# A change to a kernel

A Trainium2 kernel in raw Bass. Each change is traced through the code before it is run; then its result is given, and at the end why.

## The inputs

The reference program's inputs, by name, type and shape:

~~~text
L0_attn_x: float32 [2, 1024, 128]
L0_attn_time_decay: float32 [128, 1]
L0_attn_time_first: float32 [128, 1]
L0_attn_time_mix: float32 [1, 1, 128]
L0_attn_Wk: float32 [128, 128]
L0_attn_Wv: float32 [128, 128]
L0_attn_Wr: float32 [128, 128]
L0_attn_Wo: float32 [128, 128]
L0_ffn_gate_W: float32 [128, 8]
L0_ffn_gate_b: float32 [8]
L0_ffn_W1: float32 [8, 128, 256]
L0_ffn_b1: float32 [8, 256]
L0_ffn_W2: float32 [8, 256, 128]
L0_ffn_b2: float32 [8, 128]
L0_ffn_ln_gamma: float32 [128]
L0_ffn_ln_beta: float32 [128]
~~~

## The kernel

This version passes the check below. Parts that the changes do not touch are left out, as marked.

~~~python
import math
from contextlib import ExitStack
import concourse.bass as bass
from concourse import mybir
ALU = mybir.AluOpType
ACT = mybir.ActivationFunctionType
AXX = mybir.AxisListType.X
F32 = mybir.dt.float32
BF16 = mybir.dt.bfloat16
I32 = mybir.dt.int32
P = 128
LN_EPS = 1e-5
K_MAX = 60.0
EXP_MAX = math.exp(K_MAX)
WK_EPS = 1e-9
ALPHA = 0.5
CHUNK = 512
TPC = CHUNK // P
STARTS = dict(
    stats_x={0: 4.20, 1: 5.51, 2: 8.67, 3: 9.98},
    shift_x={0: 7.09, 1: 8.55, 2: 12.17, 3: 13.14},
    params={0: 12.29},
# ... lines 23 to 69 left out
AUX = 8
A_MEAN, A_VAR, A_RSTD, A_G0, A_G1, A_POS1, A_POS2, A_TOK = range(AUX)
def build_program(nc, x, time_decay, time_first, time_mix, wk, wv, wr, wo,
                  gate_w, gate_b, w1, b1, w2, b2, ln_gamma, ln_beta, out):
    B, T, C = x.shape
    E, _, H = w1.shape
    TOKENS = B * T
    NT = TOKENS // P
    NQ = TOKENS // CHUNK
    QPB = T // CHUNK
    HC = H // P
    SLOT_TILES = NT + E - 1
    BIN_TILES = NT + 1
    BIN = BIN_TILES * P
    NO_TILE = E * BIN_TILES
    SLOTS = (NO_TILE + 1) * P
    ROW1 = C + AUX
    ROW2 = C + ROW1
    STAGED = 6
    ROWS_AHEAD = 5
    FILL = 1 << 20
    assert C == P and T % CHUNK == 0 and H == HC * P
    xt_dram = x.rearrange("b t c -> (b t) c").rearrange("(n p) c -> p n c", p=P)
    out_rows = out.rearrange("b t c -> (b t) c")
    out_tiles = out_rows.rearrange("(n p) c -> p n c", p=P)
    sorted1 = nc.dram_tensor("sorted1", (SLOTS, ROW1), F32, kind="Internal").ap()
    sorted2 = nc.dram_tensor("sorted2", (SLOTS, ROW2), F32, kind="Internal").ap()
    with ExitStack() as ctx:
        def sb(name, shape, dt=F32):
            return ctx.enter_context(nc.sbuf_tensor(name, shape, dt))
        def sem(name):
            return ctx.enter_context(nc.semaphore(name))
        bank = [ctx.enter_context(nc.psum_tensor(f"bank{i}", [P, 512], F32)) for i in range(8)]
# ... lines 103 to 128 left out
        before = sb("before", [P, P], BF16)
# ... lines 130 to 138 left out
        fill = sb("fill", [P, ROW2])
        rows2 = sb("rows2", [P, SLOT_TILES, ROW2])
        rows3 = sb("rows3", [P, SLOT_TILES, ROW2])
        taken = {"rows2": 0, "rows3": 0}
        def over(name, a, b):
            at = taken[name]
            taken[name] += a * b
            assert taken[name] <= SLOT_TILES * ROW2
            flat_rows = (rows2 if name == "rows2" else rows3)[:].rearrange("p s w -> p (s w)")
            return flat_rows[:, at:at + a * b].rearrange("p (a b) -> p a b", b=b)
# ... lines 149 to 182 left out
        count_i = sb("count_i", [1, 2, E], I32)
# ... lines 184 to 198 left out
        mv2 = sb("mv2", [P, 2, SLOT_TILES, 2])
        sd = sb("sd", [P, 2, SLOT_TILES])
        rs2 = sb("rs2", [P, 2, SLOT_TILES])
        shift = sb("shift", [P, SLOT_TILES])
        ln_eps = sb("ln_eps", [P, 1])
        s_w1d = sem("w1_staged")
        s_w1s = [sem(f"w1_staged{i}") for i in range(STAGED)]
        LOADS = 8
        CONSTS = 16
# ... lines 208 to 220 left out
        s_fill = sem("fill_ready")
        s_filled = [sem("sorted1_filled"), sem("sorted2_filled")]
# ... lines 223 to 278 left out
        s_cn = sem("counts")
# ... lines 280 to 282 left out
        s_in2 = [sem(f"rows2_in{i}") for i in range(LOADS)]
# ... lines 284 to 286 left out
        s_out = sem("out_rows")
# ... lines 288 to 290 left out
        s_hps = sem("h_psum")
        s_h = sem("h")
        s_eps = sem("expert_psum")
        s_row = sem("row2_written")
        s_res = sem("residual_sum")
        s_st2 = [sem("inner_stats"), sem("outer_stats")]
        s_mv2 = [sem("inner_moments"), sem("outer_moments")]
        s_sd = [sem("inner_deviation"), sem("outer_deviation")]
        s_rs2 = [sem("inner_rstd"), sem("outer_rstd")]
        s_tg = sem("times_gamma")
        s_zz = sem("inner_norm")
        s_shift = sem("outer_shift")
        s_yy = sem("outer_norm")
        psX = bank[0][:, 0:CHUNK]
        psT = [bank[0], bank[1]]
        psK, psV, psR = (bank[i][:, 0:CHUNK] for i in (2, 3, 4))
        psO = [bank[5], bank[1]]
        psO_late = [bank[1][:, 0:2 * P], bank[0][:, 0:2 * P]]
        psX1_late = [bank[6][:, 0:2 * P], bank[3][:, 0:2 * P]]
        psX1 = bank[6][:, 0:CHUNK]
        psG = bank[7][:, 0:NT * E]
        psP = bank[7][:, NT * E:NT * E + NT * 2 * E]
        psN = bank[2][:, 0:2 * E]
        psH = [bank[2], bank[3]]
        psE = [bank[5], bank[6]]
        filler = (fill[:, C:], fill[:])
        sorted_rows = (sorted1, sorted2)
        block = ctx.enter_context(nc.Block())
        def pair(s):
            if s % 2 == 1:
                return slice(s - 1, s + 1)
            return slice(s, s + 1) if s == SLOT_TILES - 1 else None
        def pairs(s):
            return s // 2 + 1
        def tile_pipeline(stages):
            todo = [(s + lag, -lag, n, s, do) for n, (lag, do) in enumerate(stages) for s in range(SLOT_TILES)]
            for *_, s, do in sorted(todo, key=lambda t: t[:3]):
                do(s)
        def values(engine, ap, high):
            return nc.values_load_multi_w_load_instructions(
                ap, engines=[engine], min_val=0, max_val=high,
                skip_runtime_bounds_check_because="counts of tokens and of tiles, cut off on the chip")[1]
        def tiles_of(q):
            return slice(q * TPC, (q + 1) * TPC)
        def pipeline(stages):
            todo = [(at, q, do) for name, do in stages.items() for q, at in STARTS[name].items()]
            for _, q, do in sorted(todo, key=lambda t: t[:2]):
                do(q)
        @block.sync
        def _(sp):
            def load_x(q):
                sp.dma_start(xin[:, q * TPC:(q + 1) * TPC, :],
                             xt_dram[:, q * TPC:(q + 1) * TPC, :]).then_inc(s_x[q], 16)
# ... lines 344 to 347 left out
            sp.dma_start(gw[:], gate_w).then_inc(s_gate, 16)
            sp.dma_start(gb[:], gate_b[None, :].to_broadcast([P, E])).then_inc(s_gate, 16)
            sp.dma_start(b2_rows[:], b2).then_inc(s_b2, 16)
            for q in range(2, NQ):
# ... lines 352 to 354 left out
            sp.dma_start(w2_all[:], w2.rearrange("e (j p) d -> p (e j) d", p=P)).then_inc(s_w2, 16)
            sp.dma_start(gamma[:], ln_gamma[None, :].to_broadcast([P, C])).then_inc(s_norm, 16)
            sp.dma_start(beta[:], ln_beta[None, :].to_broadcast([P, C])).then_inc(s_norm, 16)
            for q in range(NQ):
                sp.wait_ge(s_x1, TPC * (q + 1))
# ... lines 360 to 362 left out
            for i in range(3):
                sp.dma_start(b2_split[i:i + 1, :].rearrange("a (e d) -> a e d", e=E), b2_part[:, i, :]).then_inc(s_b2r, 16)
            sp.wait_ge(s_fill, 2)
            for r in range(2):
                sp.dma_start(sorted_rows[r][NO_TILE * P:, :], filler[r]).then_inc(s_filled[r], 16)
            def fill_tails(r, some):
                n = values(mybir.EngineType.SP, count_i[0:1, r, some], TOKENS)
                for e in range(E)[some]:
                    sp.dma_start(sorted_rows[r][bass.ds(n[e - some.start] + e * BIN, P), :], filler[r]).then_inc(s_filled[r], 16)
            w1f = w1_all[:].rearrange("p e h -> p (e h)")
            def stage_w1(s, e):
                n = SLOT_TILES + s
                sp.wait_ge(s_h, n - STAGED + 1)
                sp.dma_start(w1s[:, n % STAGED, :], w1f[:, bass.ds(e * (H + HC), H + HC)]).then_inc(s_w1s[n % STAGED], 16)
            def load_row(r, s, tile, dst, s_in):
                if s >= LOADS:
                    sp.wait_ge(s_in[s % LOADS], 16 * (s // LOADS))
                if s == 0:
                    sp.wait_ge(s_filled[r], 16 * (E + 1))
                    sp.wait_ge((s_sc1, s_sc2)[r], 16 * (NT, SLOT_TILES)[r])
                sp.dma_start(dst, sorted_rows[r][bass.ds(tile * P, P), :]).then_inc(s_in[s % LOADS], 16)
            sp.wait_ge(s_cn, 1)
            fill_tails(0, slice(0, E // 2))
            sp.wait_ge(s_eid, 1)
            for s in range(SLOT_TILES):
                tile = values(mybir.EngineType.SP, tid[0:1, 0, s:s + 1], NO_TILE)
                load_row(0, s, tile[0], rows2[:, s, C:], s_in2)
            fill_tails(1, slice(0, E))
            sp.wait_ge(s_eid, 2)
            tile = values(mybir.EngineType.SP, tid[0:1, 1, :], NO_TILE)
            expert = values(mybir.EngineType.SP, eid[0:1, 1, :], E - 1)
            for s in range(STAGED):
                stage_w1(s, expert[s])
            for s in range(SLOT_TILES + ROWS_AHEAD):
                if s < SLOT_TILES:
                    load_row(1, s, tile[s], rows3[:, s, :], s_in3)
                if ROWS_AHEAD <= s < SLOT_TILES - STAGED + ROWS_AHEAD:
                    stage_w1(s - ROWS_AHEAD + STAGED, expert[s - ROWS_AHEAD + STAGED])
            sp.wait_ge(s_out, 16 * SLOT_TILES)
        @block.gpsimd
        def _(pool):
# ... lines 404 to 406 left out
            g.memset(minus_half[:], -0.5).then_inc(s_const, 1)
            pool.wait_ge(s_const, 2)
            g.affine_select(out=ident[:], in_=ident[:], compare_op=ALU.not_equal, fill=1.0, base=0,
                            pattern=[[-1, P]], channel_multiplier=1).then_inc(s_ident, 1)
            g.affine_select(out=before[:], in_=before[:], compare_op=ALU.is_ge, fill=1.0, base=0,
                            pattern=[[-1, P]], channel_multiplier=1).then_inc(s_const, 1)
            pool.wait_ge(s_ident, 1)
            g.tensor_scalar(centering[:], ident[:], 0.5, -0.5 / C, ALU.mult, ALU.add).then_inc(s_wo, 1)
            g.memset(xprev[:, :, 0:1], 0.0).then_inc(s_const, 1)
            g.memset(sum_kv[:, :, 0:1], 0.0).then_inc(s_const, 1)
            g.memset(ln_eps[:], LN_EPS).then_inc(s_const, 1)
            g.memset(ones_b[:], 1.0).then_inc(s_const, 1)
            g.memset(ones_row[:], 1.0).then_inc(s_const, 1)
            g.memset(spin[:], 1.0).then_inc(s_const, 1)
            g.memset(all_ones[:], 1.0).then_inc(s_const, 1)
            g.memset(keep_e[:], 1.0).then_inc(s_const, 1)
            pool.wait_ge(s_const, 12)
            g.memset(keep_e[:, 0:1], 0.0).then_inc(s_const, 1)
            g.iota(expert_no[:], pattern=[[1, E]], base=0, channel_multiplier=0,
                   allow_small_or_imprecise_dtypes=True).then_inc(s_const, 1)
            g.iota(bin_start[:], pattern=[[0, TPC], [0, 2], [BIN, E]], base=0, channel_multiplier=0,
                   allow_small_or_imprecise_dtypes=True).then_inc(s_const, 1)
            g.iota(slot_tile[:], pattern=[[1, SLOT_TILES], [0, E]], base=0, channel_multiplier=0,
                   allow_small_or_imprecise_dtypes=True).then_inc(s_const, 1)
            g.iota(rows1[:, :, C + A_TOK:C + A_TOK + 1].bitcast(I32), pattern=[[P, NT], [1, 1]], base=0,
                   channel_multiplier=1).then_inc(s_const, 1)
            g.memset(fill[:], 0.0).then_inc(s_fill, 1)
            pool.wait_ge(s_fill, 1)
            g.memset(fill[:, 2 * C + A_POS2:2 * C + A_TOK + 1].bitcast(I32), FILL).then_inc(s_fill, 1)
            rstd_out = (rs[:, 0, :], rs[:, 1, :], rows1[:, :, C + A_RSTD])
            def power(n, q, t):
                pool.wait_ge(s_ve[n], q + 1)
                g.tensor_tensor(rstd_out[n][:, t], veps[:, n, t], minus_half[:, t], ALU.pow).then_inc(s_rs[n], 1)
            def rstd_x(q):
                t = tiles_of(q)
                pool.wait_ge(s_mv, q + 1)
                g.tensor_scalar(veps[:, 0, t], mv[:, t, 1], LN_EPS, None, ALU.add).then_inc(s_ve[0], 1)
                power(0, q, t)
                if q == NQ - 1:
                    split_b2()
            def rstd_of_squares(n, q):
                t = tiles_of(q)
                pool.wait_ge(s_sq[n - 1], q + 1)
                g.tensor_scalar(veps[:, n, t], ssq[:, n - 1, t], 1.0 / C, LN_EPS, ALU.mult, ALU.add).then_inc(s_ve[n], 1)
                power(n, q, t)
            def split_b2():
                pool.wait_ge(s_b2, 16)
                g.tensor_copy(b2_part[:, 0, :], b2_rows[:]).then_inc(s_b2s, 1)
                pool.wait_ge(s_b2s, 1)
                g.tensor_tensor(b2_rows[:], b2_rows[:], b2_part[:, 0, :], ALU.subtract).then_inc(s_b2s, 1)
                pool.wait_ge(s_b2s, 2)
                g.tensor_copy(b2_part[:, 1, :], b2_rows[:]).then_inc(s_b2s, 1)
                pool.wait_ge(s_b2s, 3)
                g.tensor_tensor(b2_rows[:], b2_rows[:], b2_part[:, 1, :], ALU.subtract).then_inc(s_b2s, 1)
                pool.wait_ge(s_b2s, 4)
                g.tensor_copy(b2_part[:, 2, :], b2_rows[:]).then_inc(s_b2s, 1)
            def gate_kv(q):
                c = q % 2
                pool.wait_ge(s_wkv, q + 1)
                pool.wait_ge(s_sg, q + 1)
                if q >= 2:
                    pool.wait_ge(s_rw, q - 1)
                g.tensor_tensor(gkv[:, c], sg[:, c], wkv[:, c], ALU.mult).then_inc(s_gkv, 1)
            def gated(q):
                c = q % 2
                pool.wait_ge(s_gkv, q + 1)
                pool.wait_ge(s_rec, q + 1)
                if q >= 2:
                    pool.wait_ge(s_ops, TPC * (q - 1))
                g.tensor_tensor(rw[:, c], gkv[:, c], rec[:, c], ALU.mult).then_inc(s_rw, 1)
            def scatter1(q, part):
                i = q * TPC + part
                pool.wait_ge(s_pos, q + 1)
                pool.wait_ge(s_gates, q + 1)
                pool.wait_ge(s_mm, q + 1)
                at = C + A_POS1
                g.indirect_dma_start(sorted1, bass.IndirectOffsetOnAxis(ap=rows1[:, i, at:at + 1].bitcast(I32), axis=0),
                                     rows1[:, i, :], None).then_inc(s_sc1, 16)
            pipeline(dict(rstd_x=rstd_x, gate_kv=gate_kv, gated_p=gated,
                          rstd_o=lambda q: rstd_of_squares(1, q), rstd_x1=lambda q: rstd_of_squares(2, q),
                          scatter_0=lambda q: scatter1(q, 0), scatter_1=lambda q: scatter1(q, 1),
                          scatter_2=lambda q: scatter1(q, 2), scatter_3=lambda q: scatter1(q, 3)))
            for s in range(SLOT_TILES):
                pool.wait_ge(s_row, s + 1)
                at = 2 * C + A_POS2
                g.indirect_dma_start(sorted2, bass.IndirectOffsetOnAxis(ap=rows2[:, s, at:at + 1].bitcast(I32), axis=0),
                                     rows2[:, s, :], None, bounds_check=SLOTS - 1, oob_is_err=False).then_inc(s_sc2, 16)
            pool.wait_ge(s_out_x1, 16 * NQ)
            for s in range(SLOT_TILES):
                pool.wait_ge(s_yy, s + 1)
                at = 2 * C + A_TOK
                g.indirect_dma_start(out_rows, bass.IndirectOffsetOnAxis(ap=rows3[:, s, at:at + 1].bitcast(I32), axis=0),
                                     rows3[:, s, 0:C], None, bounds_check=TOKENS - 1, oob_is_err=False,
                                     compute_op=ALU.add).then_inc(s_out, 16)
        @block.scalar
        def _(act):
            a = nc.scalar
            act.preload_act_table(ACT.Exp)
            for n, w in ((0, wk), (2, wr)):
                act.dma_start(wnat[:, n, :], w).then_inc(s_wnat, 16)
            act.dma_start(mix[:], time_mix.rearrange("a b c -> c (a b)")).then_inc(s_small, 16)
            act.dma_start(decay_in[:], time_decay).then_inc(s_small, 16)
            act.dma_start(first_in[:], time_first).then_inc(s_small, 16)
            act.wait_ge(s_wtps, 1)
            a.activation(wT[:].rearrange("p n c -> p (n c)"), bank[2][:], ACT.Copy).then_inc(s_wt, 1)
            def params():
                act.wait_ge(s_small, 16 * 3)
                a.activation(decay_e[:], decay_in[:], ACT.Exp).then_inc(s_par, 1)
                act.wait_ge(s_par, 1)
                a.activation(decay[:], decay_e[:], ACT.Exp, scale=-1.0).then_inc(s_par, 1)
                a.activation(first[:], first_in[:], ACT.Exp).then_inc(s_par, 1)
            def norm_x(q):
                act.wait_ge(s_shx, q + 1)
                t = tiles_of(q)
                for i in range(q * TPC, (q + 1) * TPC):
                    a.activation(xn[:, i, :], xin[:, i, :], ACT.Identity, bias=shift_in[:, i:i + 1],
                                 scale=rs[:, 0, i:i + 1]).then_inc(s_xn, 1)
                if q == 0:
                    params()
                a.activation(minus_mean[:, t], mv[:, t, 0], ACT.Copy, scale=-1.0)
                a.activation(rows1[:, t, C + A_MEAN:C + A_VAR + 1], mv[:, t, :], ACT.Copy).then_inc(s_mm, 1)
            def scale_prev(q):
                b, o = q // QPB, (q % QPB) * CHUNK
                act.wait_ge(s_xtps, TPC * (q + 1))
                if q == 0:
                    act.wait_ge(s_rest, 1)
                a.activation(xprev[:, b, 1 + o:1 + o + CHUNK], psX, ACT.Copy, scale=mix_rest[:, 0:1]).then_inc(s_xp, 1)
            def kexp(q):
                c = q % 2
                act.wait_ge(s_kps, q + 1)
                if q >= 2:
                    act.wait_ge(s_kv, q - 1)
                    act.wait_ge(s_kc, q - 1)
                a.activation(exp_k[:, c], psK, ACT.Exp).then_inc(s_ke, 1)
            def tanh_r(q):
                c = q % 2
                act.wait_ge(s_rps, q + 1)
                if q >= 2:
                    act.wait_ge(s_sg, q - 1)
                a.activation(th[:, c], psR, ACT.Tanh, scale=0.5).then_inc(s_th, 1)
            def sigmoid(q):
                c = q % 2
                act.wait_ge(s_th, q + 1)
                if q == 0:
                    act.wait_ge(s_const, CONSTS)
                if q >= 2:
                    act.wait_ge(s_gkv, q - 1)
                a.activation(sg[:, c], th[:, c], ACT.Identity, bias=all_ones[:, 0:1]).then_inc(s_sg, 1)
            def o_tile(q, i):
                if q == NQ - 1:
                    return psO_late[i // 2][:, i % 2 * P:(i % 2 + 1) * P]
                return psO[q % 2][:, i * P:(i + 1) * P]
# ... lines 559 to 571 left out
            def scaled_o(q):
                act.wait_ge(s_rs[1], q + 1)
                for i in range(TPC):
                    n = q * TPC + i
                    ins = a.activation(xn[:, n, :], o_tile(q, i), ACT.Copy, scale=rs[:, 1, n:n + 1])
                ins.then_inc(s_so, 1)
            def squares_x1(q):
                act.wait_ge(s_x1, TPC * (q + 1))
                act.wait_ge(s_mm, q + 1)
                for i in range(TPC):
                    n = q * TPC + i
                    ins = a.activation(xn[:, n, :], rows1[:, n, 0:C], ACT.Square, bias=minus_mean[:, n:n + 1],
                                       accum_out=ssq[:, 1, n:n + 1])
                ins.then_inc(s_sq[1], 1)
# ... lines 586 to 595 left out
            def gate_exp(q):
                t = slice(q * TPC, (q + 1) * TPC)
                act.wait_ge(s_dl, q + 1)
                a.activation(el[:, t], dl[:, t], ACT.Exp).then_inc(s_el, 1)
            pipeline(dict(norm_x=norm_x, scale_prev=scale_prev, exp_k=kexp, tanh_r=tanh_r, sigmoid=sigmoid,
                          squares_o=squares_o, scaled_o=scaled_o, copy_x1=copy_x1, squares_x1=squares_x1, gate_exp=gate_exp))
            def xT_copy(n):
                act.wait_ge(s_tps, n + 1)
                if n >= 2:
                    act.wait_ge(s_hps, n - 1)
                a.activation(xT[:, n % 2], psT[n % 2][:, 0:P], ACT.Copy).then_inc(s_tsb, 1)
            def relu(n):
                act.wait_ge(s_hps, n + 1)
                if n >= 3:
                    act.wait_ge(s_eps, n - 2)
                for j in range(HC):
                    ins = a.activation(hT[:, n % 3, j * P:(j + 1) * P], psH[n % 2][:, j * P:(j + 1) * P],
                                       ACT.Relu, bias=w1s[:, n % STAGED, H + j:H + j + 1])
                ins.then_inc(s_h, 1)
            def deviation(n, s):
                t2 = pair(s)
                if t2:
                    act.wait_ge(s_mv2[n], s + 1)
                    a.activation(sd[:, n, t2], mv2[:, n, t2, 1], ACT.Sqrt, bias=ln_eps[:, 0:1]).then_inc(s_sd[n], 1)
            def outer(s):
                act.wait_ge(s_shift, pairs(s))
                a.activation(rows3[:, s, 0:C], rows3[:, s, C:2 * C], ACT.Identity, bias=shift[:, s:s + 1],
                             scale=rs2[:, 1, s:s + 1]).then_inc(s_yy, 1)
            act.wait_ge(s_cn, 1)
            act.wait_ge(s_fill, 2)
            late = slice(E // 2, E)
            n_late = values(mybir.EngineType.Activation, count_i[0:1, 0, late], TOKENS)
            for e in range(E)[late]:
                act.dma_start(sorted1[bass.ds(n_late[e - late.start] + e * BIN, P), :], filler[0]).then_inc(s_filled[0], 16)
            act.preload_act_table(ACT.Sqrt)
            tile_pipeline([(1.11, xT_copy), (2.55, relu)])
            tile_pipeline([(1.54, lambda s: xT_copy(SLOT_TILES + s)), (2.89, lambda s: relu(SLOT_TILES + s)),
                           (5.82, lambda s: deviation(0, s)), (9.31, lambda s: deviation(1, s)), (10.93, outer)])
        @block.tensor
        def _(pe):
            t = nc.tensor
            pe.wait_ge(s_ident, 1)
            pe.wait_ge(s_wnat, 64)
            for n in range(3):
                t.transpose(bank[2][:, n * C:(n + 1) * C], wnat[:, n, :], ident[:])
            pe.wait_ge(s_wo, 1)
            t.matmul(bank[2][:, 3 * C:4 * C], wnat[:, 3, :], centering[:], start=True, stop=True).then_inc(s_wtps, 1)
            def transpose_params():
                pe.wait_ge(s_const, CONSTS)
                pe.wait_ge(s_gate, 32)
                t.matmul(bank[6][:, 0:E], all_ones[:], gw[:], start=True, stop=True).then_inc(s_gsum, 1)
                pe.wait_ge(s_moe, 16)
                t.transpose(bank[1][:, 0:E * HC], b1_rows[:], ident[0:E * HC, 0:E * HC]).then_inc(s_b1ps, 1)
            def transpose_xn(q):
                if q >= 1:
                    pe.wait_ge(s_xm, q)
                for i in range(TPC):
                    pe.wait_ge(s_xn, q * TPC + i + 1)
                    t.transpose(psX[:, i * P:(i + 1) * P], xn[:, q * TPC + i, :], ident[:]).then_inc(s_xtps, 1)
            def project_k(q):
                pe.wait_ge(s_xm, q + 1)
                if q == 0:
                    pe.wait_ge(s_wt, 1)
                else:
                    pe.wait_ge(s_ke, q)
                t.matmul(psK, wT[:, 0, :], xm[:, q % 3], start=True, stop=True).then_inc(s_kps, 1)
            def project_v(q):
                if q >= 1:
                    pe.wait_ge(s_kv, q)
                t.matmul(psV, wT[:, 1, :], xm[:, q % 3], start=True, stop=True).then_inc(s_vps, 1)
            def project_r(q):
                if q >= 1:
                    pe.wait_ge(s_th, q)
                t.matmul(psR, wT[:, 2, :], xm[:, q % 3], start=True, stop=True).then_inc(s_rps, 1)
                if q == 0:
                    transpose_params()
# ... lines 672 to 703 left out
            def places(q):
# ... lines 705 to 714 left out
                for j in range(TPC - 1):
                    t.matmul(at[:, j + 1:], ones_b[:], hots[:, q * TPC + j, None].to_broadcast([P, TPC - 1 - j, 2 * E]),
                             start=False, stop=False)
                t.matmul(at, before[:], hots[:, q * TPC:(q + 1) * TPC], start=False, stop=True).then_inc(s_cnt, 1)
                if q == NQ - 2:
                    pe.wait_ge(s_ke, NQ)
                    tally(range(NT - TPC))
            def tally(some):
                for j in some:
                    ins = t.matmul(psN, ones_b[:], hot[:, j].rearrange("p r e -> p (r e)"), start=(j == 0), stop=(j == NT - 1))
                return ins
            pipeline(dict(transpose_xn=transpose_xn, project_k=project_k, project_v=project_v, project_r=project_r, output=output,
                          transpose_x1=transpose_x1, gate=gate, places=places))
            def expert_of(r):
                return nc.values_load_multi_w_load_instructions(
                    eid[0:1, r, :], engines=[mybir.EngineType.PE], min_val=0, max_val=E - 1,
                    skip_runtime_bounds_check_because="a count from 0, cut off at E - 1")[1]
            def turn(n):
                s = n % SLOT_TILES
                if n < SLOT_TILES:
                    pe.wait_ge(s_xs, n + 1)
                    src = rows2[:, s, C:2 * C]
                else:
                    pe.wait_ge(s_in3[s % LOADS], 16 * (s // LOADS + 1))
                    src = rows3[:, s, 0:C]
                if n >= 2:
                    pe.wait_ge(s_tsb, n - 1)
                t.transpose(psT[n % 2][:, 0:P], src, ident[:]).then_inc(s_tps, 1)
            def hidden(n):
                pe.wait_ge(s_tsb, n + 1)
                if n < SLOT_TILES:
                    pe.wait_ge(s_w1d, n + 1)
                else:
                    before_n = len([m for m in range(SLOT_TILES, n) if m % STAGED == n % STAGED])
                    pe.wait_ge(s_w1s[n % STAGED], 16 * (before_n + 1))
                if n >= 2:
                    pe.wait_ge(s_h, n - 1)
                for j in range(HC):
                    ins = t.matmul(psH[n % 2][:, j * P:(j + 1) * P], w1s[:, n % STAGED, j * P:(j + 1) * P],
                                   xT[:, n % 2], start=True, stop=True)
                ins.then_inc(s_hps, 1)
            w2f = w2_all[:].rearrange("p a d -> p (a d)")
            def second(n, e):
                pe.wait_ge(s_h, n + 1)
                if 2 <= n < SLOT_TILES + 2:
                    pe.wait_ge(s_row, n - 1)
                elif n >= 2:
                    pe.wait_ge(s_res, n - 1 - SLOT_TILES)
                for j in range(HC):
                    t.matmul(psE[n % 2][:, 0:C], hT[:, n % 3, j * P:(j + 1) * P],
                             w2f[:, bass.ds(e * (HC * C) + j * C, C)], start=(j == 0), stop=False)
                t.matmul(psE[n % 2][:, 0:C], ones_row[:], b2_split[:, bass.ds(e * C, C)],
                         start=False, stop=True).then_inc(s_eps, 1)
            def keep_clock_up(n):
                for _ in range(n):
                    t.matmul(bank[4][:], ones_b[:], spin[:], start=True, stop=True)
            pe.wait_ge(s_th, NQ)
            pe.wait_ge(s_eid, 1)
            keep_clock_up(16)
            pe.wait_ge(s_w2, 16)
            pe.wait_ge(s_b2r, 48)
            first_expert = expert_of(0)
            tile_pipeline([(0.55, turn), (1.86, hidden), (3.47, lambda s: second(s, first_expert[s]))])
            keep_clock_up(28)
            pe.wait_ge(s_eid, 2)
            second_expert = expert_of(1)
            tile_pipeline([(0.72, lambda s: turn(SLOT_TILES + s)), (2.29, lambda s: hidden(SLOT_TILES + s)),
                           (3.7, lambda s: second(SLOT_TILES + s, second_expert[s]))])
        @block.vector
        def _(dve):
            v = nc.vector
            def stats_x(q):
                dve.wait_ge(s_x[q], 16)
                for i in range(q * TPC, (q + 1) * TPC):
                    v_ = v.bn_stats(st[:, i, :], xin[:, i, :])
                v_.then_inc(s_st, 1)
                dve.wait_ge(s_st, q + 1)
                for i in range(q * TPC, (q + 1) * TPC):
                    v_ = v.bn_aggr(mv[:, i, :], st[:, i, :])
                v_.then_inc(s_mv, 1)
            def shift_x(q):
                t = tiles_of(q)
                dve.wait_ge(s_rs[0], q + 1)
                v.scalar_tensor_tensor(shift_in[:, t], mv[:, t, 0], -1.0, rs[:, 0, t], ALU.mult,
                                       ALU.mult).then_inc(s_shx, 1)
                if q == 0:
                    dve.wait_ge(s_small, 16 * 3)
                    v.tensor_scalar(mix_rest[:], mix[:], -1.0, 1.0, ALU.mult, ALU.add).then_inc(s_rest, 1)
            def params(q):
                dve.wait_ge(s_par, 3)
                v.tensor_scalar(decay_rest[:], decay[:], -1.0, 1.0, ALU.mult, ALU.add).then_inc(s_we, 1)
                dve.wait_ge(s_we, 1)
                v.tensor_scalar(eps_div[:], decay_rest[:], first[:, 0:1], 1.0, ALU.mult, ALU.add).then_inc(s_we, 1)
                dve.wait_ge(s_we, 2)
                v.reciprocal(eps_rec[:], eps_div[:]).then_inc(s_we, 1)
                dve.wait_ge(s_we, 3)
                v.tensor_scalar(sum_k[:, :, 0], eps_rec[:, 0:1].to_broadcast([P, B]), WK_EPS, None,
                                ALU.mult).then_inc(s_we, 1)
                v.tensor_scalar(eps_step[:], decay_rest[:], eps_rec[:, 0:1], WK_EPS, ALU.mult, ALU.mult).then_inc(s_we, 1)
            def center_gate():
                dve.wait_ge(s_gsum, 1)
                v.scalar_tensor_tensor(gwc[:], bank[6][:, 0:E], -1.0 / C, gw[:], ALU.mult, ALU.add).then_inc(s_gwc, 1)
            def mix_x(q):
                b, o = q // QPB, (q % QPB) * CHUNK
                dve.wait_ge(s_xp, q + 1)
                if q >= 3:
                    dve.wait_ge(s_rps, q - 2)
                if q == 0:
                    dve.wait_ge(s_const, CONSTS)
                v.scalar_tensor_tensor(xm[:, q % 3], psX, mix[:, 0:1], xprev[:, b, o:o + CHUNK],
                                       ALU.mult, ALU.add).then_inc(s_xm, 1)
            def clamp_k(q):
                c = q % 2
                dve.wait_ge(s_ke, q + 1)
                if q == 0:
                    dve.wait_ge(s_we, 5)
                v.tensor_scalar(ke[:, c], exp_k[:, c], EXP_MAX, eps_step[:, 0:1], ALU.min, ALU.add).then_inc(s_kc, 1)
            def kv_product(q):
                c = q % 2
                dve.wait_ge(s_ke, q + 1)
                dve.wait_ge(s_vps, q + 1)
                v.scalar_tensor_tensor(kv[:, c], exp_k[:, c], EXP_MAX, psV, ALU.min, ALU.mult).then_inc(s_kv, 1)
            lam = decay[:, 0:1].to_broadcast([P, CHUNK])
            def scan_k(q):
                b, c, o = q // QPB, q % 2, (q % QPB) * CHUNK
                if q >= 1:
                    dve.wait_ge(s_sk, q)
                dve.wait_ge(s_kc, q + 1)
                v.tensor_tensor_scan(sum_k[:, b, 1 + o:1 + o + CHUNK], lam, ke[:, c],
                                     sum_k[:, b, o:o + 1], ALU.mult, ALU.add).then_inc(s_sk, 1)
            def scan_kv(q):
                b, c, o = q // QPB, q % 2, (q % QPB) * CHUNK
                if q >= 1:
                    dve.wait_ge(s_skv, q)
                dve.wait_ge(s_kv, q + 1)
                v.tensor_tensor_scan(sum_kv[:, b, 1 + o:1 + o + CHUNK], lam, kv[:, c],
                                     sum_kv[:, b, o:o + 1], ALU.mult, ALU.add).then_inc(s_skv, 1)
            def wk_sum(q):
                b, c, o = q // QPB, q % 2, (q % QPB) * CHUNK
                dve.wait_ge(s_sk, q + 1)
                v.scalar_tensor_tensor(wks[:, c], ke[:, c], first[:, 0:1], sum_k[:, b, o:o + CHUNK],
                                       ALU.mult, ALU.add).then_inc(s_wks, 1)
            def recip(q):
                c = q % 2
                dve.wait_ge(s_wks, q + 1)
                if q >= 2:
                    dve.wait_ge(s_rw, q - 1)
                v.reciprocal(rec[:, c], wks[:, c]).then_inc(s_rec, 1)
            def wkv_sum(q):
                b, c, o = q // QPB, q % 2, (q % QPB) * CHUNK
                dve.wait_ge(s_skv, q + 1)
                if q >= 2:
                    dve.wait_ge(s_gkv, q - 1)
                v.scalar_tensor_tensor(wkv[:, c], kv[:, c], first[:, 0:1], sum_kv[:, b, o:o + CHUNK],
                                       ALU.mult, ALU.add).then_inc(s_wkv, 1)
            def gated(q):
                c = q % 2
                dve.wait_ge(s_gkv, q + 1)
                dve.wait_ge(s_rec, q + 1)
                dve.wait_ge(s_rw, q)
                dve.wait_ge(s_ops, TPC * (q - 1))
                v.tensor_tensor(rw[:, c], gkv[:, c], rec[:, c], ALU.mult).then_inc(s_rw, 1)
# ... lines 877 to 889 left out
            def scale_logits(q):
                dve.wait_ge(s_gps, q + 1)
                dve.wait_ge(s_rs[2], q + 1)
                tt = tiles_of(q)
                v.tensor_tensor(scaled[:, tt], psG.rearrange("p (n e) -> p n e", e=E)[:, tt],
                                rows1[:, tt, C + A_RSTD:C + A_RSTD + 1].to_broadcast([P, TPC, E]), ALU.mult).then_inc(s_sc, 1)
            def add_gate_bias(q):
                dve.wait_ge(s_sc, q + 1)
                dve.wait_ge(s_gate, 32)
                tt = tiles_of(q)
                v.tensor_tensor(logit[:, tt], scaled[:, tt], gb[:, None, :].to_broadcast([P, TPC, E]),
                                ALU.add).then_inc(s_lo, 1)
            def sort_logits(q):
                dve.wait_ge(s_lo, q + 1)
                for i in range(q * TPC, (q + 1) * TPC):
                    v_ = v.max(top[:, i, :], logit[:, i, :])
                v_.then_inc(s_top, 1)
            def sort_experts(q):
                dve.wait_ge(s_top, q + 1)
                for i in range(q * TPC, (q + 1) * TPC):
                    v_ = v.max_index(topi[:, i, :], top[:, i, :], logit[:, i, :])
                v_.then_inc(s_topi, 1)
            def onehots(q):
                dve.wait_ge(s_topi, q + 1)
                tt = tiles_of(q)
                v.tensor_tensor(hot[:, tt], expert_no[:, None, None, :].to_broadcast([P, TPC, 2, E]),
                                topi[:, tt, 0:2, None].to_broadcast([P, TPC, 2, E]), ALU.is_equal).then_inc(s_hot, 1)
            def gate_shift(q):
                tt = tiles_of(q)
                dve.wait_ge(s_top, q + 1)
                v.tensor_tensor(dl[:, tt], top[:, tt], top[:, tt, 0:1].to_broadcast([P, TPC, E]),
                                ALU.subtract).then_inc(s_dl, 1)
            def gates(q):
                tt = tiles_of(q)
                dve.wait_ge(s_el, q + 1)
                v.tensor_reduce(den[:, tt], el[:, tt], AXX, ALU.add).then_inc(s_den, 1)
                dve.wait_ge(s_den, q + 1)
                v.reciprocal(rows1[:, tt, C + A_G0], den[:, tt]).then_inc(s_g0, 1)
                dve.wait_ge(s_g0, q + 1)
                v.tensor_tensor(rows1[:, tt, C + A_G1], el[:, tt, 1], rows1[:, tt, C + A_G0], ALU.mult).then_inc(s_gates, 1)
            count = [0]
            def step(ins):
                ins.then_inc(s_tr, 1)
                count[0] += 1
                dve.wait_ge(s_tr, count[0])
            def tallies(q):
                dve.wait_ge(s_bins, 1)
                counts = psN[0:1, :].rearrange("p (r e) -> p r e", e=E)
                v.tensor_copy(count_i[:], counts).then_inc(s_cn, 1)
                step(v.tensor_scalar(count_up[:], counts, float(P - 1), None, ALU.add))
                step(v.tensor_scalar(ntile_i[:], count_up[:], P.bit_length() - 1, None, ALU.logical_shift_right))
                step(v.tensor_scalar(skip[:], ntile_i[:], -1.0, float(BIN_TILES), ALU.mult, ALU.add))
            def place(q):
                tt = tiles_of(q)
                dve.wait_ge(s_cnt, q + 1)
                v.tensor_tensor(placed[:, tt], psP[:, q * TPC * 2 * E:(q + 1) * TPC * 2 * E].rearrange("p (n r e) -> p n r e", r=2, e=E),
                                hot[:, tt], ALU.mult).then_inc(s_placed, 1)
                dve.wait_ge(s_placed, q + 1)
                with nc.allow_low_precision(reason="slots are whole numbers far below 2 ** 24"):
                    v.tensor_reduce(rows1[:, tt, C + A_POS1:C + A_POS2 + 1].bitcast(I32), placed[:, tt], AXX,
                                    ALU.add).then_inc(s_pos, 1)
            pipeline(dict(stats_x=stats_x, shift_x=shift_x, params=params, mix_x=mix_x, clamp_k=clamp_k, kv_product=kv_product,
                          scan_k=scan_k, scan_kv=scan_kv, wk_sum=wk_sum, recip=recip, wkv_sum=wkv_sum,
# ... lines 953 to 956 left out
            for r in range(2):
                step(v.tensor_tensor_scan(cum[:, r], keep_e[:], ntile_i[:, r], 0.0, ALU.mult, ALU.add))
                step(v.tensor_tensor(done_e[:, r], cum[:, r, None, :].to_broadcast([1, SLOT_TILES, E]), slot_tile[:],
                                     ALU.is_le))
                step(v.tensor_reduce(eid_f[:, r], done_e[:, r], AXX, ALU.add))
                v.tensor_scalar(eid[:, r], eid_f[:, r], float(E - 1), None, ALU.min)
                step(v.tensor_tensor(skipped[:, r], done_e[:, r], skip[:, r, None, :].to_broadcast([1, SLOT_TILES, E]),
                                     ALU.mult))
                step(v.tensor_reduce(tid_f[:, r], skipped[:, r], AXX, ALU.add))
                step(v.tensor_tensor(tid_s[:, r], tid_f[:, r], slot_tile[:, :, 0], ALU.add))
                v.tensor_scalar(tid[:, r], tid_s[:, r], float(NO_TILE), None, ALU.min).then_inc(s_eid, 1)
            dve.wait_ge(s_eid, 1)
            def aux(rows, s, what):
                return rows[:, s, 2 * C + what:2 * C + what + 1]
            def norm_rows(s):
                dve.wait_ge(s_in2[s % LOADS], 16 * (s // LOADS + 1))
                v.tensor_scalar(rows2[:, s, C:2 * C], rows2[:, s, C:2 * C], aux(rows2, s, A_MEAN),
                                aux(rows2, s, A_RSTD), ALU.subtract, ALU.mult).then_inc(s_xs, 1)
            def write_row(s):
                dve.wait_ge(s_eps, s + 1)
                v.scalar_tensor_tensor(rows2[:, s, 0:C], psE[s % 2][:, 0:C], ALPHA, rows2[:, s, C:2 * C],
                                       ALU.mult, ALU.add)
                v.scalar_tensor_tensor(rows2[:, s, C:2 * C], psE[s % 2][:, 0:C], aux(rows2, s, A_G0),
                                       rows2[:, s, C:2 * C], ALU.mult, ALU.add).then_inc(s_row, 1)
            w1f = w1_all[:].rearrange("p e h -> p (e h)")
            def stage_w1(s, e):
                if s >= STAGED:
                    dve.wait_ge(s_h, s - STAGED + 1)
                v.tensor_copy(w1s[:, s % STAGED, :], w1f[:, bass.ds(e * (H + HC), H + HC)]).then_inc(s_w1d, 1)
            dve.wait_ge(s_w1, 16)
            dve.wait_ge(s_b1, 1)
# ... lines 988 to 991 left out
            low, mid = (lambda s: rows3[:, s, 0:C]), (lambda s: rows3[:, s, C:2 * C])
            def add_choice(s):
                n = SLOT_TILES + s
                dve.wait_ge(s_eps, n + 1)
                dve.wait_ge(s_in3[s % LOADS], 16 * (s // LOADS + 1))
                v.scalar_tensor_tensor(mid(s), psE[n % 2][:, 0:C], aux(rows3, s, A_G1), mid(s),
                                       ALU.mult, ALU.add).then_inc(s_res, 1)
            def stats2(n, s):
                dve.wait_ge((s_res, s_zz)[n], s + 1)
                v.bn_stats(st2[:, n, s, :], mid(s)).then_inc(s_st2[n], 1)
            def moments2(n, s):
                dve.wait_ge(s_st2[n], s + 1)
                v.bn_aggr(mv2[:, n, s, :], st2[:, n, s, :]).then_inc(s_mv2[n], 1)
            def times_gamma(s):
                dve.wait_ge(s_mv2[0], s + 1)
                dve.wait_ge(s_tps, SLOT_TILES + s + 1)
                v.scalar_tensor_tensor(low(s), mid(s), mv2[:, 0, s, 0:1], gamma[:], ALU.subtract,
                                       ALU.mult).then_inc(s_tg, 1)
            def rstd2(n, s):
                t2 = pair(s)
                if t2:
                    dve.wait_ge(s_sd[n], pairs(s))
                    v.reciprocal(rs2[:, n, t2], sd[:, n, t2]).then_inc(s_rs2[n], 1)
            def inner(s):
                dve.wait_ge(s_tg, s + 1)
                dve.wait_ge(s_rs2[0], pairs(s))
                v.scalar_tensor_tensor(mid(s), low(s), rs2[:, 0, s:s + 1], beta[:], ALU.mult,
                                       ALU.add).then_inc(s_zz, 1)
            def outer_shift(s):
                t2 = pair(s)
                if t2:
                    dve.wait_ge(s_rs2[1], pairs(s))
                    v.scalar_tensor_tensor(shift[:, t2], mv2[:, 1, t2, 0], -1.0, rs2[:, 1, t2],
                                           ALU.mult, ALU.mult).then_inc(s_shift, 1)
            dve.wait_ge(s_norm, 32)
            tile_pipeline([(5.03, add_choice), (5.22, lambda s: stats2(0, s)), (5.64, lambda s: moments2(0, s)),
                           (6.08, times_gamma), (6.75, lambda s: rstd2(0, s)), (8.14, inner),
                           (8.37, lambda s: stats2(1, s)), (9.05, lambda s: moments2(1, s)),
                           (10.0, lambda s: rstd2(1, s)), (10.07, outer_shift)])
_INS = ['L0_attn_x', 'L0_attn_time_decay', 'L0_attn_time_first', 'L0_attn_time_mix', 'L0_attn_Wk',
        'L0_attn_Wv', 'L0_attn_Wr', 'L0_attn_Wo', 'L0_ffn_gate_W', 'L0_ffn_gate_b', 'L0_ffn_W1',
        'L0_ffn_b1', 'L0_ffn_W2', 'L0_ffn_b2', 'L0_ffn_ln_gamma', 'L0_ffn_ln_beta']
def kernel(**inputs):
    import numpy as np
    import concourse.bacc as bacc
    from concourse.bass_utils import run_bass_kernel_spmd as run
    nc = bacc.Bacc("TRN2", target_bir_lowering=False, num_devices=1)
    arrays, args = {}, []
    for name in _INS:
        a = np.ascontiguousarray(inputs[name])
        arrays[f"in_{name}"] = a
        args.append(nc.dram_tensor(f"in_{name}", a.shape, mybir.dt.from_np(a.dtype), kind="ExternalInput").ap())
    o = nc.dram_tensor("o", arrays["in_L0_attn_x"].shape, F32, kind="ExternalOutput").ap()
# ... lines 1045 to 1048 left out
~~~

## The check

Each version is built for the chip and then run in the instruction-level simulator with its race detector on. The run must end, and the outputs must be finite and agree with the reference within bounds. A version can fail by a data race, a semaphore race, a deadlock, NaN or inf, wrong values, a read of memory that it has not written, or a refusal by the build. The simulator fills memory that was never written with NaN and refuses most reads of bytes that still belong to an earlier tile.

## Change 1, to the kernel above

~~~diff
--- before.py
+++ after.py
@@ -82,9 +82,10 @@
     BIN_TILES = NT + 1
     BIN = BIN_TILES * P
     NO_TILE = E * BIN_TILES
+    AT = 3 * C
     SLOTS = (NO_TILE + 1) * P
     ROW1 = C + AUX
-    ROW2 = C + ROW1
+    ROW2 = 2 * C + ROW1
     STAGED = 6
     ROWS_AHEAD = 5
     FILL = 1 << 20
@@ -300,7 +301,8 @@
         s_tg = sem("times_gamma")
         s_zz = sem("inner_norm")
         s_shift = sem("outer_shift")
-        s_yy = sem("outer_norm")
+        s_xsh = sem("x1_shifted")
+        s_yy = [sem("outer_norm"), sem("whole_rows")]
         psX = bank[0][:, 0:CHUNK]
         psT = [bank[0], bank[1]]
         psK, psV, psR = (bank[i][:, 0:CHUNK] for i in (2, 3, 4))
@@ -313,15 +315,13 @@
         psN = bank[2][:, 0:2 * E]
         psH = [bank[2], bank[3]]
         psE = [bank[5], bank[6]]
-        filler = (fill[:, C:], fill[:])
+        filler = (fill[:, 2 * C:], fill[:])
         sorted_rows = (sorted1, sorted2)
         block = ctx.enter_context(nc.Block())
-        def pair(s):
-            if s % 2 == 1:
-                return slice(s - 1, s + 1)
-            return slice(s, s + 1) if s == SLOT_TILES - 1 else None
-        def pairs(s):
-            return s // 2 + 1
+        def whole(s):
+            return s % 2 == 0
+        def whole_before(s):
+            return (s + 1) // 2
         def tile_pipeline(stages):
             todo = [(s + lag, -lag, n, s, do) for n, (lag, do) in enumerate(stages) for s in range(SLOT_TILES)]
             for *_, s, do in sorted(todo, key=lambda t: t[:3]):
@@ -386,7 +386,7 @@
             sp.wait_ge(s_eid, 1)
             for s in range(SLOT_TILES):
                 tile = values(mybir.EngineType.SP, tid[0:1, 0, s:s + 1], NO_TILE)
-                load_row(0, s, tile[0], rows2[:, s, C:], s_in2)
+                load_row(0, s, tile[0], rows2[:, s, 2 * C:], s_in2)
             fill_tails(1, slice(0, E))
             sp.wait_ge(s_eid, 2)
             tile = values(mybir.EngineType.SP, tid[0:1, 1, :], NO_TILE)
@@ -432,7 +432,7 @@
                    channel_multiplier=1).then_inc(s_const, 1)
             g.memset(fill[:], 0.0).then_inc(s_fill, 1)
             pool.wait_ge(s_fill, 1)
-            g.memset(fill[:, 2 * C + A_POS2:2 * C + A_TOK + 1].bitcast(I32), FILL).then_inc(s_fill, 1)
+            g.memset(fill[:, AT + A_POS2:AT + A_TOK + 1].bitcast(I32), FILL).then_inc(s_fill, 1)
             rstd_out = (rs[:, 0, :], rs[:, 1, :], rows1[:, :, C + A_RSTD])
             def power(n, q, t):
                 pool.wait_ge(s_ve[n], q + 1)
@@ -488,16 +488,21 @@
                           scatter_2=lambda q: scatter1(q, 2), scatter_3=lambda q: scatter1(q, 3)))
             for s in range(SLOT_TILES):
                 pool.wait_ge(s_row, s + 1)
-                at = 2 * C + A_POS2
+                at = AT + A_POS2
                 g.indirect_dma_start(sorted2, bass.IndirectOffsetOnAxis(ap=rows2[:, s, at:at + 1].bitcast(I32), axis=0),
                                      rows2[:, s, :], None, bounds_check=SLOTS - 1, oob_is_err=False).then_inc(s_sc2, 16)
             pool.wait_ge(s_out_x1, 16 * NQ)
             for s in range(SLOT_TILES):
-                pool.wait_ge(s_yy, s + 1)
-                at = 2 * C + A_TOK
-                g.indirect_dma_start(out_rows, bass.IndirectOffsetOnAxis(ap=rows3[:, s, at:at + 1].bitcast(I32), axis=0),
-                                     rows3[:, s, 0:C], None, bounds_check=TOKENS - 1, oob_is_err=False,
-                                     compute_op=ALU.add).then_inc(s_out, 16)
+                at = AT + A_TOK
+                where = bass.IndirectOffsetOnAxis(ap=rows3[:, s, at:at + 1].bitcast(I32), axis=0)
+                if whole(s):
+                    pool.wait_ge(s_yy[1], whole_before(s) + 1)
+                    g.indirect_dma_start(out_rows, where, rows3[:, s, 0:C], None, bounds_check=TOKENS - 1,
+                                         oob_is_err=False).then_inc(s_out, 16)
+                else:
+                    pool.wait_ge(s_yy[0], s - whole_before(s) + 1)
+                    g.indirect_dma_start(out_rows, where, rows3[:, s, 0:C], None, bounds_check=TOKENS - 1,
+                                         oob_is_err=False, compute_op=ALU.add).then_inc(s_out, 16)
         @block.scalar
         def _(act):
             a = nc.scalar
@@ -613,24 +618,23 @@
                                        ACT.Relu, bias=w1s[:, n % STAGED, H + j:H + j + 1])
                 ins.then_inc(s_h, 1)
             def deviation(n, s):
-                t2 = pair(s)
-                if t2:
-                    act.wait_ge(s_mv2[n], s + 1)
-                    a.activation(sd[:, n, t2], mv2[:, n, t2, 1], ACT.Sqrt, bias=ln_eps[:, 0:1]).then_inc(s_sd[n], 1)
+                act.wait_ge(s_mv2[n], s + 1)
+                a.activation(sd[:, n, s:s + 1], mv2[:, n, s, 1:2], ACT.Sqrt, bias=ln_eps[:, 0:1]).then_inc(s_sd[n], 1)
+            def shifted_x1(s):
+                if whole(s):
+                    act.wait_ge(s_shift, s + 1)
+                    a.activation(rows3[:, s, 2 * C:3 * C], rows3[:, s, 2 * C:3 * C], ACT.Identity,
+                                 bias=shift[:, s:s + 1]).then_inc(s_xsh, 1)
             def outer(s):
-                act.wait_ge(s_shift, pairs(s))
-                a.activation(rows3[:, s, 0:C], rows3[:, s, C:2 * C], ACT.Identity, bias=shift[:, s:s + 1],
-                             scale=rs2[:, 1, s:s + 1]).then_inc(s_yy, 1)
-            act.wait_ge(s_cn, 1)
-            act.wait_ge(s_fill, 2)
-            late = slice(E // 2, E)
-            n_late = values(mybir.EngineType.Activation, count_i[0:1, 0, late], TOKENS)
-            for e in range(E)[late]:
-                act.dma_start(sorted1[bass.ds(n_late[e - late.start] + e * BIN, P), :], filler[0]).then_inc(s_filled[0], 16)
+                if not whole(s):
+                    act.wait_ge(s_shift, s + 1)
+                    a.activation(rows3[:, s, 0:C], rows3[:, s, C:2 * C], ACT.Identity, bias=shift[:, s:s + 1],
+                                 scale=rs2[:, 1, s:s + 1]).then_inc(s_yy[0], 1)
             act.preload_act_table(ACT.Sqrt)
             tile_pipeline([(1.11, xT_copy), (2.55, relu)])
-            tile_pipeline([(1.54, lambda s: xT_copy(SLOT_TILES + s)), (2.89, lambda s: relu(SLOT_TILES + s)),
-                           (5.82, lambda s: deviation(0, s)), (9.31, lambda s: deviation(1, s)), (10.93, outer)])
+            tile_pipeline([(2.35, lambda s: xT_copy(SLOT_TILES + s)), (3.49, lambda s: relu(SLOT_TILES + s)),
+                           (6.46, lambda s: deviation(0, s)), (8.27, lambda s: deviation(1, s)),
+                           (8.55, shifted_x1), (9.05, outer)])
         @block.tensor
         def _(pe):
             t = nc.tensor
@@ -778,8 +782,8 @@
             keep_clock_up(28)
             pe.wait_ge(s_eid, 2)
             second_expert = expert_of(1)
-            tile_pipeline([(0.72, lambda s: turn(SLOT_TILES + s)), (2.29, lambda s: hidden(SLOT_TILES + s)),
-                           (3.7, lambda s: second(SLOT_TILES + s, second_expert[s]))])
+            tile_pipeline([(-0.61, lambda s: turn(SLOT_TILES + s)), (1.39, lambda s: hidden(SLOT_TILES + s)),
+                           (2.68, lambda s: second(SLOT_TILES + s, second_expert[s]))])
         @block.vector
         def _(dve):
             v = nc.vector
@@ -967,10 +971,10 @@
                 v.tensor_scalar(tid[:, r], tid_s[:, r], float(NO_TILE), None, ALU.min).then_inc(s_eid, 1)
             dve.wait_ge(s_eid, 1)
             def aux(rows, s, what):
-                return rows[:, s, 2 * C + what:2 * C + what + 1]
+                return rows[:, s, AT + what:AT + what + 1]
             def norm_rows(s):
                 dve.wait_ge(s_in2[s % LOADS], 16 * (s // LOADS + 1))
-                v.tensor_scalar(rows2[:, s, C:2 * C], rows2[:, s, C:2 * C], aux(rows2, s, A_MEAN),
+                v.tensor_scalar(rows2[:, s, C:2 * C], rows2[:, s, 2 * C:3 * C], aux(rows2, s, A_MEAN),
                                 aux(rows2, s, A_RSTD), ALU.subtract, ALU.mult).then_inc(s_xs, 1)
             def write_row(s):
                 dve.wait_ge(s_eps, s + 1)
@@ -1008,26 +1012,27 @@
                 v.scalar_tensor_tensor(low(s), mid(s), mv2[:, 0, s, 0:1], gamma[:], ALU.subtract,
                                        ALU.mult).then_inc(s_tg, 1)
             def rstd2(n, s):
-                t2 = pair(s)
-                if t2:
-                    dve.wait_ge(s_sd[n], pairs(s))
-                    v.reciprocal(rs2[:, n, t2], sd[:, n, t2]).then_inc(s_rs2[n], 1)
+                dve.wait_ge(s_sd[n], s + 1)
+                v.reciprocal(rs2[:, n, s:s + 1], sd[:, n, s:s + 1]).then_inc(s_rs2[n], 1)
             def inner(s):
                 dve.wait_ge(s_tg, s + 1)
-                dve.wait_ge(s_rs2[0], pairs(s))
+                dve.wait_ge(s_rs2[0], s + 1)
                 v.scalar_tensor_tensor(mid(s), low(s), rs2[:, 0, s:s + 1], beta[:], ALU.mult,
                                        ALU.add).then_inc(s_zz, 1)
             def outer_shift(s):
-                t2 = pair(s)
-                if t2:
-                    dve.wait_ge(s_rs2[1], pairs(s))
-                    v.scalar_tensor_tensor(shift[:, t2], mv2[:, 1, t2, 0], -1.0, rs2[:, 1, t2],
-                                           ALU.mult, ALU.mult).then_inc(s_shift, 1)
+                dve.wait_ge(s_rs2[1], s + 1)
+                v.scalar_tensor_tensor(shift[:, s:s + 1], mv2[:, 1, s, 0:1], -1.0, rs2[:, 1, s:s + 1],
+                                       ALU.mult, ALU.mult).then_inc(s_shift, 1)
+            def outer_sum(s):
+                if whole(s):
+                    dve.wait_ge(s_xsh, whole_before(s) + 1)
+                    v.scalar_tensor_tensor(low(s), mid(s), rs2[:, 1, s:s + 1], rows3[:, s, 2 * C:3 * C], ALU.mult,
+                                           ALU.add).then_inc(s_yy[1], 1)
             dve.wait_ge(s_norm, 32)
-            tile_pipeline([(5.03, add_choice), (5.22, lambda s: stats2(0, s)), (5.64, lambda s: moments2(0, s)),
-                           (6.08, times_gamma), (6.75, lambda s: rstd2(0, s)), (8.14, inner),
-                           (8.37, lambda s: stats2(1, s)), (9.05, lambda s: moments2(1, s)),
-                           (10.0, lambda s: rstd2(1, s)), (10.07, outer_shift)])
+            tile_pipeline([(5.06, add_choice), (5.74, lambda s: stats2(0, s)), (6.01, lambda s: moments2(0, s)),
+                           (6.62, times_gamma), (6.74, lambda s: rstd2(0, s)), (6.86, inner),
+                           (7.28, lambda s: stats2(1, s)), (7.7, lambda s: moments2(1, s)),
+                           (8.21, lambda s: rstd2(1, s)), (8.48, outer_shift), (8.95, outer_sum)])
 _INS = ['L0_attn_x', 'L0_attn_time_decay', 'L0_attn_time_first', 'L0_attn_time_mix', 'L0_attn_Wk',
         'L0_attn_Wv', 'L0_attn_Wr', 'L0_attn_Wo', 'L0_ffn_gate_W', 'L0_ffn_gate_b', 'L0_ffn_W1',
         'L0_ffn_b1', 'L0_ffn_W2', 'L0_ffn_b2', 'L0_ffn_ln_gamma', 'L0_ffn_ln_beta']
~~~

### Trace

1. The diff, in order.
- Constants: `AT = 3 * C`; `ROW2` becomes `2 * C + ROW1`, so `fill`, `rows2`, `rows3` and `sorted2` widen by C floats per row.
- Semaphores: `s_xsh` is new; `s_yy` becomes a pair.
- `filler[0]` becomes `fill[:, 2 * C:]`; `pair` and `pairs` give way to `whole` and `whole_before`.
- SP: the first load goes to `rows2[:, s, 2 * C:]`.
- Pool: the `FILL` memset and the index columns move to `AT`; the output scatter splits into plain writes for even s and accumulates for odd s.
- ACT: `deviation` works per slot; `shifted_x1` is new; `outer` keeps odd s only; a block of DMA fills of `sorted1` under `late` is deleted; the second pipeline has new lags.
- PE: new lags in the second pipeline.
- DVE: `aux` moves to `AT`; `norm_rows` reads columns 2C to 3C; the statistics work per slot; `outer_sum` is new; new lags.

2. Widths. With C = 128 and AUX = 8, ROW1 = 136 and ROW2 = 392. `fill[:, 2 * C:]` is 392 - 256 = 136 columns, which matches a `sorted1` row. `fill[:]` is 392, which matches `sorted2`. `rows2[:, s, 2 * C:]` is 136, matching the load. The auxiliary fields occupy 384 to 391. The memset covers AT + A_POS2 to AT + A_TOK, which are 390 and 391, inside the row. Widths agree.

3. Does the second `fill` memset overlap the first without order? `pool.wait_ge(s_fill, 1)` stands between them, and SP issues fills only after `sp.wait_ge(s_fill, 2)`. That closes it.

4. `AT` and `taken`. The overlay limit is `SLOT_TILES * ROW2`, which only grows, so the assertion in `over` still holds. Many overlay definitions are left out. SBUF growth is 512 bytes times SLOT_TILES for each of `rows2` and `rows3`, plus 512 for `fill`. `STARTS` names q = 0 to 3, so with NQ = 4 there are 2048 tokens, NT = 16 and SLOT_TILES = 15 + E. For E = 8 that is 23 slots and about 24,064 bytes of growth. The total cannot be formed from the printed allocations.

5. `norm_rows(s)`. It waits on `s_in2[s % LOADS]`, reads 2C to 3C as loaded, and writes C to 2C. The transposing `turn` reads C to 2C after `s_xs`. `write_row` then fills 0 to C and rewrites C to 2C. Columns 2C to 392 are those the load wrote. So all 392 columns of `rows2[:, s, :]` are written before the scatter, which waits `s_row >= s + 1`. No unwritten column goes to `sorted2`.

6. The deleted ACT block. It held `act.wait_ge(s_cn, 1)`, `act.wait_ge(s_fill, 2)`, the read of `count_i` for `late = slice(E // 2, E)`, and for each such e a DMA into `sorted1` with `.then_inc(s_filled[0], 16)`. Which other lines perform those fills now? The printed sources of `s_filled[0]` are these:
- `sp.dma_start(sorted_rows[r][NO_TILE * P:, :], filler[r]).then_inc(s_filled[r], 16)` with r = 0: one increment of 16.
- `fill_tails(0, slice(0, E // 2))`: E // 2 increments of 16.

The diff leaves this second call at `slice(0, E // 2)`; it was not widened to E.

7. The consumer is in `load_row`, at s = 0: `sp.wait_ge(s_filled[r], 16 * (E + 1))`. It too is unchanged. Before the change the sum is 1 + E // 2 + (E - E // 2) = E + 1 increments, exactly the required number. After it the sum is 1 + E // 2. For E = 8 the semaphore ends at 80 and the wait wants 144. For E = 2 it ends at 32 against 48. No E of at least 1 closes the gap, since E - E // 2 is at least 1.

8. Could `fill_tails(1, slice(0, E))` supply the missing amount? It increments `s_filled[1]`, a different semaphore, and stands after the loop of r = 0 loads on the same SP queue. It does not reach `s_filled[0]`. For r = 1 the count is 1 + E, which is the required E + 1, so that side is whole. In the left-out regions another increment cannot be read; the old printed total already met the wait exactly, so none was needed there.

9. Following the stall. SP runs to `fill_tails(0, ...)`, passes `s_cn` and `s_eid` at 1, loads the first `tid` value, and stops in `load_row(0, 0, ...)` before its DMA. `s_in2[0]` stays 0. DVE stops at `norm_rows(0)`, which wants `s_in2[0] >= 16`. PE stops at `turn(0)` on `s_xs >= 1`, after its clock-keeping matmuls. ACT stops at `xT_copy(0)` on `s_tps >= 1`. Pool, after its scatters into `sorted1`, stops at `s_row >= 1`. Every queue is blocked, and none of these waits can produce the missing increment.

10. Does something fail earlier? Everything before the stall runs attention and gating with unchanged `STARTS`. The altered accesses there are the `fill` memsets (step 3) and the fills from `filler[0]` and `filler[1]`, whose shapes match. The fills at `n[e] + e * BIN` keep their old addresses in `sorted1`. Left-out overlay lines were not altered.

11. The remaining edits, briefly. `whole_before(s) + 1` at s = 0 is 1 and at s = 2 is 2, the order of the even slots; for odd s = 1, `s - whole_before(s) + 1` = 1 - 1 + 1 = 1 and for s = 3 it is 3 - 2 + 1 = 2. Both match their increments. `deviation` reads `mv2[:, n, s, 1:2]` after `s_mv2[n] >= s + 1`. `rstd2` waits `s_sd[n] >= s + 1`, one increment per slot. `outer_shift` gives one `s_shift` per slot, and `shifted_x1` and `outer` wait s + 1.

12. Tail operands. `outer_sum` reads columns 2C to 3C after `s_xsh`, and `low(s)` was last read by `inner`, which precedes `s_zz`, the statistics and `s_shift`. The three inputs lie in SBUF at partition 0, so the different-quadrant hang the Trainium skill describes for VectorE does not arise. For even s the plain scatter overwrites rows of `out`, after `pool.wait_ge(s_out_x1, 16 * NQ)`. How first and second choices make that replacement and the odd accumulates agree is not reached by this run.

13. Weighing. The shortfall on `s_filled[0]` does not depend on timing: half the fills were deleted with their increments, while the wait still asks for E + 1. It is met before any changed expert-phase access executes. The open points are the unformable SBUF total and left-out lines, neither of which shows a fault. The forecast is a hang at SP's first `load_row`, whether found at the build or in the simulator.

Verdict before the run: it deadlocks (chance of passing: 3 in 100).

### Result

The version deadlocked.

~~~text
DeadlockException: Deadlock detected!
simulate(): machine quiescent with 14 timeline(s) still parked — deadlock:
  Core 0: SP is stuck at I-122 (EventSemaphore, just before kernel.py:383): sorted1_filled (Sem124) is 80 and must be >= 144. Everything found on this core that adds to it has run; SP I-116 (DMACopy, kernel.py:371) is the last in program order.
  Core 0: ACT is stuck at I-1457 (Activation, kernel.py:611): xsT_psum (Sem211) is 0 and must be >= 1. PE I-2220 (Matmult, kernel.py:746) would add 1, but PE is stuck at it; 45 more instructions would add to it.
  Core 0: DVE is stuck at I-4082 (TensorScalarPtr, kernel.py:977): rows2_in0 (Sem191) is 0 and must be >= 16. SP I-129 (DMACopy, kernel.py:38
~~~

## Trying a fix

Steps 6 and 7 found it: sorted1_filled at 80 is 16 * (1 + 4), while 144 is 16 * (E + 1) with E = 8. The deleted late loop on ACT supplied four fills. Restoring it also initialises their bin tails; lowering the wait would not.

~~~diff
--- before.py
+++ after.py
@@ -631,4 +631,10 @@
                     a.activation(rows3[:, s, 0:C], rows3[:, s, C:2 * C], ACT.Identity, bias=shift[:, s:s + 1],
                                  scale=rs2[:, 1, s:s + 1]).then_inc(s_yy[0], 1)
+            act.wait_ge(s_cn, 1)
+            act.wait_ge(s_fill, 2)
+            late = slice(E // 2, E)
+            n_late = values(mybir.EngineType.Activation, count_i[0:1, 0, late], TOKENS)
+            for e in range(E)[late]:
+                act.dma_start(sorted1[bass.ds(n_late[e - late.start] + e * BIN, P), :], filler[0]).then_inc(s_filled[0], 16)
             act.preload_act_table(ACT.Sqrt)
             tile_pipeline([(1.11, xT_copy), (2.55, relu)])
~~~

Four restored fills raise 80 to 144, and the new filler[0] has the 136 columns of a sorted1 row. Their waits are met before the expert phase. The build already reached simulation, so SBUF space held. The hang hid the changed tail: plain and accumulating scatters now mix over out, each token appearing once in the second sort, and the new lags show no cycle. A race report there is the main risk. Chance of passing: 84 in 100.

The patched version passed the check.

The pass confirms that the hang is gone and that the values agree, plain and accumulating scatters included; nothing ran on a chip. The patch cures the fault: the late tails are filled again and counted. It gives up only the deletion of the ACT block, and adds no order beyond what stood before. Widening `fill_tails(0, slice(0, E // 2))` to all E on SP is another place to mend, not run.

## Why change 1 failed

The rule is arithmetic from the code: a wait must not ask for more than all its increments add. Before the change the ACT block's own increments made the total exact, with none to spare, so no order of events could save the shortened sum. A chip would hang as well (not run): the Trainium skill's page on debugging hangs names an unsatisfiable set of semaphore waits as a usual cause.

The trace in hindsight. The forecast was right. Steps 6 and 7 decided it, by listing the remaining increments of `s_filled[0]` and setting them against the unchanged wait. Step 9's stall points for SP, ACT and DVE match the message, and PE's too; Pool's is not in the printed part.

Step 4 left the SBUF total open, and step 10 leaned on unaltered left-out lines. The failing run reached the simulator, so the build found space for the 24,064 added bytes. Step 12 left open how the even plain writes and odd accumulates agree; the patched version keeps that scheme, and its pass covers the outputs under this check. The try's statement that each token appears once in the second sort rests in part on left-out lines of `places`.

To carry over. When a change deletes instructions that increment a semaphore, list every `then_inc` that goes with it and add up what remains against each unchanged wait, especially where two engines share the increments of one semaphore.
